# A change to a kernel

A Trainium2 kernel in raw Bass. Each change is traced through the code before it is run; then its result is given, and at the end why.

## The reference

~~~python
import numpy as np
import jax
import jax.numpy as jnp
def _softmax(x, axis=-1):
    return jax.nn.softmax(x, axis=axis)
def _gelu(x):
    return jax.nn.gelu(x, approximate=True)
def _silu(x):
    return jax.nn.silu(x)
def _sigmoid(x):
    return jax.nn.sigmoid(x)
def _layernorm(x, axis=-1, eps=1e-05):
    m = jnp.mean(x, axis=axis, keepdims=True)
    v = jnp.var(x, axis=axis, keepdims=True)
    return (x - m) / jnp.sqrt(v + eps)
def _scatter_add(tgt, idx, src, axis=0):
    return tgt.at[idx].add(src)
def _segment_sum(src, seg, n):
    return jax.ops.segment_sum(src, seg, n)
kernel_name = 'mk_conv_seq_d2_conv_nchw128_r2_b4e403'
def setup_inputs(seed: int=0):
    np.random.seed(seed)
    _w = jnp.asarray
    def _rec_inputs():
        import jax
        import jax.numpy as jnp
        _gk = jax.random.key(seed)
        x = -0.000125 + 0.9999 * jax.random.normal(jax.random.fold_in(_gk, 1), (16, 64, 64, 64), jnp.float32)
        return x
    x = _rec_inputs()
    def _L0_conv_setup():
        import jax, jax.numpy as jnp
        import numpy as np
        from jax import lax
        H_STEP = 1.0 / 3.0
        N_STEPS = 3
        def _conv(x, w):
            return lax.conv_general_dilated(x, w, window_strides=(1, 1), padding='SAME', dimension_numbers=('NCHW', 'OIHW', 'NCHW'))
        key = jax.random.key(seed)
        ks = jax.random.split(key, 5)
        B, C, H, W = (16, 64, 64, 64)
        fan_in = C * 9
        return {'x': jax.random.normal(ks[0], (B, C, H, W), dtype=jnp.float32), 'w1': jax.random.normal(ks[1], (C, C, 3, 3), dtype=jnp.float32) * (2.0 / fan_in) ** 0.5, 'b1': jax.random.normal(ks[2], (C,), dtype=jnp.float32) * 0.01, 'w2': jax.random.normal(ks[3], (C, C, 3, 3), dtype=jnp.float32) * (2.0 / fan_in) ** 0.5, 'b2': jax.random.normal(ks[4], (C,), dtype=jnp.float32) * 0.01}
    _L0_conv_all = _L0_conv_setup()
    _L0_conv_in = {k: v for k, v in _L0_conv_all.items() if k in ('w1', 'b1', 'w2', 'b2')}
    del _L0_conv_all
    def _L1_conv_setup():
        import jax, jax.numpy as jnp
        import numpy as np
        MIDC = 64
        HEADS = 8
        HEADC = MIDC // HEADS
        EPS = 1e-05
        def _ln(t, w, b):
            m = t.mean(-1, keepdims=True)
            s = jnp.std(t, axis=-1, ddof=1, keepdims=True)
            return w * ((t - m) / (s + EPS)) + b
        key = jax.random.key(seed)
        ks = jax.random.split(key, 8)
        B, C, H, W = (8, MIDC, 128, 128)
        s = 1.0 / np.sqrt(C)
        x = jax.random.normal(ks[0], (B, C, H, W), dtype=jnp.float32)
        qkv_w = jax.random.normal(ks[1], (3 * C, C), dtype=jnp.float32) * s
        o1_w = jax.random.normal(ks[2], (C, C), dtype=jnp.float32) * s
        o2_w = jax.random.normal(ks[3], (C, C), dtype=jnp.float32) * s
        kln_w = 1.0 + 0.1 * jax.random.normal(ks[4], (HEADS, 1, HEADC), dtype=jnp.float32)
        kln_b = 0.1 * jax.random.normal(ks[5], (HEADS, 1, HEADC), dtype=jnp.float32)
        vln_w = 1.0 + 0.1 * jax.random.normal(ks[6], (HEADS, 1, HEADC), dtype=jnp.float32)
        vln_b = 0.1 * jax.random.normal(ks[7], (HEADS, 1, HEADC), dtype=jnp.float32)
        return {'x': x, 'qkv_w': qkv_w, 'o1_w': o1_w, 'o2_w': o2_w, 'kln_w': kln_w, 'kln_b': kln_b, 'vln_w': vln_w, 'vln_b': vln_b}
    _L1_conv_all = _L1_conv_setup()
    _L1_conv_in = {k: v for k, v in _L1_conv_all.items() if k in ('qkv_w', 'o1_w', 'o2_w', 'kln_w', 'kln_b', 'vln_w', 'vln_b')}
    del _L1_conv_all
    return {'x': x, 'L0_conv_w1': _L0_conv_in['w1'], 'L0_conv_b1': _L0_conv_in['b1'], 'L0_conv_w2': _L0_conv_in['w2'], 'L0_conv_b2': _L0_conv_in['b2'], 'L1_conv_qkv_w': _L1_conv_in['qkv_w'], 'L1_conv_o1_w': _L1_conv_in['o1_w'], 'L1_conv_o2_w': _L1_conv_in['o2_w'], 'L1_conv_kln_w': _L1_conv_in['kln_w'], 'L1_conv_kln_b': _L1_conv_in['kln_b'], 'L1_conv_vln_w': _L1_conv_in['vln_w'], 'L1_conv_vln_b': _L1_conv_in['vln_b']}
def reference(x, L0_conv_w1, L0_conv_b1, L0_conv_w2, L0_conv_b2, L1_conv_qkv_w, L1_conv_o1_w, L1_conv_o2_w, L1_conv_kln_w, L1_conv_kln_b, L1_conv_vln_w, L1_conv_vln_b):
    import jax
    import jax.numpy as jnp
    def _L0_conv_ref(x, w1, b1, w2, b2):
        import jax, jax.numpy as jnp
        import numpy as np
        from jax import lax
        H_STEP = 1.0 / 3.0
        N_STEPS = 3
        def _conv(x, w):
            return lax.conv_general_dilated(x, w, window_strides=(1, 1), padding='SAME', dimension_numbers=('NCHW', 'OIHW', 'NCHW'))
        for _ in range(N_STEPS):
            t = jax.nn.relu(_conv(x, w1) + b1[None, :, None, None])
            x = x + H_STEP * (_conv(t, w2) + b2[None, :, None, None])
        return jax.nn.relu(x)
    def _L1_conv_ref(x, qkv_w, o1_w, o2_w, kln_w, kln_b, vln_w, vln_b):
        import jax, jax.numpy as jnp
        import numpy as np
        MIDC = 64
        HEADS = 8
        HEADC = MIDC // HEADS
        EPS = 1e-05
        def _ln(t, w, b):
            m = t.mean(-1, keepdims=True)
            s = jnp.std(t, axis=-1, ddof=1, keepdims=True)
            return w * ((t - m) / (s + EPS)) + b
        B, C, H, W = x.shape
        hc = C // HEADS
        N = H * W
        qkv = jnp.einsum('oc,bchw->bhwo', qkv_w, x)
        qkv = qkv.reshape(B, N, HEADS, 3 * hc).transpose(0, 2, 1, 3)
        q, k, v = jnp.split(qkv, 3, axis=-1)
        k = _ln(k, kln_w, kln_b)
        v = _ln(v, vln_w, vln_b)
        kv = jnp.einsum('bhnd,bhne->bhde', k, v) / N
        o = jnp.einsum('bhnd,bhde->bhne', q, kv)
        o = o.transpose(0, 2, 1, 3).reshape(B, H, W, C).transpose(0, 3, 1, 2)
        ret = o + x
        u = jnp.einsum('oc,bchw->bohw', o1_w, ret)
        u = jax.nn.gelu(u, approximate=False)
        u = jnp.einsum('oc,bchw->bohw', o2_w, u) + x
        return jax.nn.gelu(u, approximate=False)
    def _gn(v, G=32, eps=1e-05):
        B_, C_, H_, W_ = v.shape
        g = v.reshape(B_, G, C_ // G, H_, W_)
        m = jnp.mean(g, axis=(2, 3, 4), keepdims=True)
        s = jnp.var(g, axis=(2, 3, 4), keepdims=True)
        return ((g - m) / jnp.sqrt(s + eps)).reshape(v.shape)
    def _ln_c(v, eps=1e-06):
        m = jnp.mean(v, axis=1, keepdims=True)
        s = jnp.var(v, axis=1, keepdims=True)
        return (v - m) / jnp.sqrt(s + eps)
    def _ln_t(v, eps=1e-05):
        m = jnp.mean(v, axis=-1, keepdims=True)
        s = jnp.var(v, axis=-1, keepdims=True)
        return (v - m) / jnp.sqrt(s + eps)
    def _to_tokens(v):
        B_, C_, H_, W_ = v.shape
        return v.reshape(B_, C_, H_ * W_).transpose(0, 2, 1)
    def _from_tokens(t, like):
        B_, C_, H_, W_ = like.shape
        return t.transpose(0, 2, 1).reshape(B_, C_, H_, W_)
    x = _L0_conv_ref(x, L0_conv_w1, L0_conv_b1, L0_conv_w2, L0_conv_b2)
    x = _L1_conv_ref(x, L1_conv_qkv_w, L1_conv_o1_w, L1_conv_o2_w, L1_conv_kln_w, L1_conv_kln_b, L1_conv_vln_w, L1_conv_vln_b)
    return x
_drawn_inputs = setup_inputs
def setup_inputs(seed=0):
    import zlib
    import numpy as np
    out = dict(_drawn_inputs(seed))
    spreads = {}
    factors = {'L0_conv_b1': 8.0, 'L0_conv_b2': 8.0}
    for name, (base, spread) in spreads.items():
        noise = np.random.default_rng([zlib.crc32(name.encode()), seed]).standard_normal(out[name].shape)
        drawn = base * np.exp(spread * noise) if base else spread * noise
        out[name] = jnp.asarray(drawn.astype(out[name].dtype))
    for name, factor in factors.items():
        out[name] = (out[name] * factor).astype(out[name].dtype)
    return out
~~~

## The kernel

This version passes the check below. Parts that the changes do not touch are left out, as marked.

~~~python
import concourse.bass as bass
from concourse import mybir
from contextlib import ExitStack
F32 = mybir.dt.float32
ALU = mybir.AluOpType
ACT = mybir.ActivationFunctionType
AX = mybir.AxisListType
IMAGES, CH, ROWS, COLS = 16, 64, 64, 64
P = 2 * CH
PAIRS = IMAGES // 2
PADDED = COLS + 2
WIDE = 2 * PADDED
STEPS = 3
H_STEP = 1.0 / 3.0
K = 3
BANK = 512
BOTH = 2 * BANK
# ... lines 18 to 24 stand in the diff
SPAN = TILES * COLS
# ... lines 26 to 55 stand in the diff
    return [(kind, k) for k in numbers]
LATE = {
    1: steps(PIXELS, 0), 2: steps(PROJECT, 0) + steps(PIXELS, 1), 3: steps(PROJECT, 1), 4: steps(PROJECT, 2) + steps(PIXELS, 2),
# ... lines 59 to 68 left out
LAST = {
# ... lines 70 to 73 left out
    25: steps(PROJECT, 7) + steps(DEVIATION, 1),
    26: steps(INVERT, 1) + steps(NORMALISE, 4, 5) + steps(OUTER, 4),
    27: steps(NORMALISE, 6, 7) + steps(OUTER, 5, 6, 7) + steps(FOLD, 0, 1, 2, 3) + steps(UP, 0),
# ... lines 77 to 86 stand in the diff
    with ctx:
        def sb(name, shape):
            return ctx.enter_context(nc.sbuf_tensor(name, shape, F32))
        def sem(name):
            return ctx.enter_context(nc.semaphore(name))
        xs = [sb(f"xs{k}", [P, ROWS + 2, PADDED]) for k in range(X_RING)]
        t = sb("t", [P, SLOTS, 2, PADDED])
        v = [sb(f"v{k}", [P, TILES, 6, 2, PADDED]) for k in range(V_RING)]
        q = sb("q", [P, 4 * TILES, WIDE])
        eo = sb("eo", [P, TILES, 2, WIDE])
# ... lines 97 to 109 stand in the diff
        o2 = sb("o2", [P, CH])
        b1_col = sb("b1_col", [P, 1])
        b2_col = sb("b2_col", [P, 1])
# ... lines 113 to 131 left out
        kvw_mean = y[1][:, 64:64 + P // HD]
        g_first = m[:, 0, 0:K * CH]
# ... lines 134 to 140 stand in the diff
        head_ps = small_ps[0:CH, :, 192:192 + CH]
# ... lines 142 to 148 stand in the diff
        rest_in = sem("rest_in")
        zeroed = sem("zeroed")
        ident_made = sem("ident_made")
        pads_made = sem("pads_made")
        mask_made = sem("mask_made")
        transposed = sem("transposed")
        w1_copied = sem("w1_copied")
        rest_made = sem("rest_made")
        setup_step = sem("setup_step")
# ... lines 158 to 168 stand in the diff
        relu_done = sem("relu_done")
        proj_ready = sem("proj_ready")
        proj_taken = sem("proj_taken")
        squares_summed = sem("squares_summed")
        std_ready = sem("std_ready")
        std_eps = sem("std_eps")
        rstd_ready = sem("rstd_ready")
# ... lines 176 to 180 left out
        gelu_done = sem("gelu_done")
        down_ready = sem("down_ready")
        down_added = sem("down_added")
# ... lines 184 to 237 left out
        def _(pool):
# ... lines 239 to 241 left out
                                    base=0, pattern=[[-1, P]], channel_multiplier=1).then_inc(ident_made, 1)
            for tile in xs:
# ... lines 244 to 251 stand in the diff
            nc.gpsimd.affine_select(out=head_mask[:, :, :], in_=head_mask[:, :, :], compare_op=ALU.is_ge, fill=0.0,
                                    base=0, pattern=[[-HD, HEADS], [0, HD]], channel_multiplier=1).then_inc(zeroed, 1)
            pool.wait_ge(zeroed, 3)
            nc.gpsimd.affine_select(out=head_mask[:, :, :], in_=head_mask[:, :, :], compare_op=ALU.is_ge, fill=0.0,
                                    base=HD - 1, pattern=[[HD, HEADS], [0, HD]], channel_multiplier=-1
# ... lines 257 to 267 stand in the diff
            for copy in range(2):
                act.dma_start(w_raw[0][:, CH * K * K * copy:CH * K * K * (copy + 1)],
                              w1.rearrange("o c y x -> o (c y x)")).then_inc(w_in[0], 16)
            act.wait_ge(transposed, 1)
            nc.scalar.activation(w1_t.rearrange("p y o -> p (y o)"), w1_ps, ACT.Copy).then_inc(w1_copied, 1)
            act.wait_ge(biases_in, 16 * 4)
            act.wait_ge(pads_made, X_RING + 1)
            def drain_conv0(unit):
                n = NUMBER[unit]
# ... lines 277 to 283 stand in the diff
                if b == BLOCKS - 1:
                    for side in range(2):
                        here, there = slice(CH * side, CH * side + CH), slice(CH * (1 - side), CH * (1 - side) + CH)
# ... lines 287 to 296 stand in the diff
                    if part == 0 and half:
                        act.wait_ge(sums_made, half)
# ... lines 299 to 311 stand in the diff
                if kind == PIXELS:
                    if k % 2 == 0:
                        act.wait_ge(x_added[k // 2], 32 * (FIRST[a, STEPS - 1] + 1))
# ... lines 315 to 323 left out
                elif kind == RELU:
                    rows = two_halves(tile, k)
                    nc.scalar.activation(rows, rows, ACT.Relu).then_inc(relu_done, 1)
                elif kind == PROJECT:
                    use = 8 * a + k
                    act.wait_ge(proj_ready, use + 1)
                    if use >= 4:
# ... lines 331 to 342 stand in the diff
                    nc.scalar.activation(rstd[k][:, :, :], rstd[k][:, :, :], ACT.Sqrt,
                                         scale=1.0 / (HD - 1)).then_inc(std_ready, 1)
                elif kind == UP:
                    use = 4 * a + k
# ... lines 347 to 353 stand in the diff
                    act.wait_ge(down_added, use + 1)
                    nc.scalar.activation(y[k % 2][:, :], y[k % 2][:, :], ACT.Gelu).then_inc(y_ready, 1)
            for it, gap, unit, sub in GAPS:
                if unit and sub == 1:
                    if unit[0] == CONV0:
# ... lines 359 to 368 stand in the diff
            linked = 0
            def link(instruction):
                nonlocal linked
                linked += 1
                instruction.then_inc(setup_step, 1)
                dve.wait_ge(setup_step, linked)
            def transform_w():
# ... lines 376 to 387 left out
                for k, op in ((1, ALU.add), (2, ALU.subtract)):
                    link(vec.tensor_tensor(to[k], g_total, rows[1], op))
                    vec.tensor_scalar(to[k], to[k], -1.0 / 6, None, ALU.mult)
                link(vec.scalar_tensor_tensor(g_total, to[5], 4.0, g_first, ALU.mult, ALU.add))
                for k, factor in ((3, 2.0), (4, -2.0)):
# ... lines 393 to 398 stand in the diff
                dve.wait_ge(rest_in, 16 * REST_DMAS)
                dve.wait_ge(ident_made, 1)
                vec.tensor_scalar(k_affine[0:CH, :], ident[0:CH, 0:CH], ln_cols[:, 0:1], None, ALU.mult)
# ... lines 402 to 405 left out
                link(vec.tensor_scalar(kvw_mean, kvw_sum, 1.0 / HD, None, ALU.mult))
                link(vec.tensor_tensor(kvw.rearrange("p (h d) -> p h d", d=HD), heads,
                                       kvw_mean.rearrange("p (h a) -> p h a", a=1).broadcast_to([P, P // HD, HD]),
# ... lines 409 to 454 stand in the diff
                def tiles_of(plane):
                    return plane.rearrange("p (s c w) -> p s c w", s=2, w=COLS)
                dve.wait_ge(sums_made, half + 1)
# ... lines 458 to 461 left out
                dve.wait_ge(v_made, transformed)
                spare = eo.rearrange("p c r w -> p (c r w)")
                first, last = spare[:, 0:BANK], spare[:, BANK:BOTH]
                vec.scalar_tensor_tensor(first, c, 0.5, a, ALU.mult, ALU.add)
                vec.scalar_tensor_tensor(last, d, 4.0, b, ALU.mult, ALU.add).then_inc(ends_made, 1)
                dve.wait_ge(ends_made, half + 1)
# ... lines 468 to 474 stand in the diff
                    dve.wait_ge(proj_taken, 8 * a + k + 1)
                    vec.tensor_reduce(rstd[k // 4][:, k % 4, :],
                                      squares[k % 2].rearrange("p i (h d) -> p (i h) d", d=HD),
                                      AX.X, ALU.add).then_inc(squares_summed, 1)
                elif kind == INVERT:
                    dve.wait_ge(std_ready, 2 * a + k + 1)
                    vec.tensor_scalar(rstd[k][:, :, :], rstd[k][:, :, :], LN_EPS, None, ALU.add).then_inc(std_eps, 1)
                    dve.wait_ge(std_eps, 2 * a + k + 1)
                    vec.reciprocal(rstd[k][:, :, :], rstd[k][:, :, :]).then_inc(rstd_ready, 1)
                elif kind == NORMALISE:
                    dve.wait_ge(rstd_ready, 2 * a + k // 4 + 1)
                    rows = kv[:, k % 4, :, :, :, 0:CH].rearrange("p i j t (h d) -> p (i j t) h d", d=HD)
                    scale = rstd[k // 4][:, k % 4, :].rearrange("p (g h a) -> p g h a", h=HEADS, a=1)
                    vec.tensor_tensor(rows, rows, scale.broadcast_to([P, 2 * 4 * 2, HEADS, HD]), ALU.mult
                                      ).then_inc(normalised, 1)
                elif kind == OUTER and k == 7:
                    dve.wait_ge(outer_read, 8 * a + 8)
                    vec.tensor_copy(outer_sb[:, :, :], outer_ps).then_inc(small_taken, 1)
                elif kind == FOLD:
                    dve.wait_ge(small_ready, 4 * a + k + 1)
                    if k == 0:
                        vec.tensor_copy(half_affine, half_ps).then_inc(small_taken, 1)
                    elif k == 1:
                        for i in range(2):
                            last = vec.tensor_tensor(kv_head[0:CH, i, :], head_ps[:, i, :],
                                                     head_mask.rearrange("p h d -> p (h d)"), ALU.mult)
                        last.then_inc(small_taken, 1)
                    elif k == 2:
                        for i in range(2):
                            last = vec.tensor_tensor(mix[:, i, :], mix_ps[:, i, :], ident[0:CH, 0:CH], ALU.add)
                        last.then_inc(small_taken, 1)
                    else:
                        vec.tensor_copy(gw[:, :], gw_ps).then_inc(small_taken, 1)
                elif kind == DOWN:
                    use = 4 * a + k
                    dve.wait_ge(down_ready, use + 1)
                    if use >= 2:
# ... lines 512 to 536 stand in the diff
            def transpose_w1():
                pe.wait_ge(ident_made, 1)
                pe.wait_ge(w_in[0], 32)
                for tap in range(K * K):
                    last = nc.tensor.transpose(w1_ps[:, CH * tap:CH * tap + CH], w_raw[0][:, tap:2 * CH * K * K:K * K],
                                               ident[0:CH, 0:CH])
                last.then_inc(transposed, 1)
# ... lines 544 to 558 left out
            def convolve_conv0(unit, sub):
# ... lines 560 to 571 left out
                for tap in (range(0, 5), range(5, K * K))[sub]:
# ... lines 573 to 576 left out
                    for side, rows in enumerate((top, bottom)):
                        for p in range(2):
                            half = slice(CH * p, CH * p + CH)
                            last = mm(to[CH * side:CH * side + CH, BANK * p:BANK * p + BANK], w1_t[half, tap, :],
# ... lines 581 to 593 stand in the diff
                for j in range(2):
# ... lines 595 to 620 stand in the diff
                if kind == PROJECT:
# ... lines 622 to 625 left out
                    for j in range(4):
# ... lines 627 to 633 stand in the diff
                elif kind == OUTER:
# ... lines 635 to 654 left out
                elif kind == UP:
# ... lines 656 to 659 left out
                    for j in range(2):
# ... lines 661 to 667 stand in the diff
                    pe.wait_ge(gelu_done, 4 * a + k + 1)
                    ring_free(a, s)
# ... lines 670 to 676 stand in the diff
            pe.wait_ge(w1_copied, 1)
            for it, gap, unit, sub in GAPS:
# ... lines 679 to 691 stand in the diff
    import numpy as np
# ... lines 693 to 696 left out
    for name in _INS:
        a = np.ascontiguousarray(inputs[name])
        arrays[f"in_{name}"] = a
        args.append(nc.dram_tensor(f"in_{name}", a.shape, mybir.dt.from_np(a.dtype), kind="ExternalInput").ap())
    args.append(nc.dram_tensor("out", (IMAGES, CH, ROWS, COLS), F32, kind="ExternalOutput").ap())
# ... lines 702 to 704 left out
~~~

## The check

Each version is built for the chip and then run in the instruction-level simulator with its race detector on. The run must end, and the outputs must be finite and agree with the reference within bounds. A version can fail by a data race, a semaphore race, a deadlock, NaN or inf, wrong values, a read of memory that it has not written, or a refusal by the build. The simulator fills memory that was never written with NaN and refuses most reads of bytes that still belong to an earlier tile. The race detector takes semaphore waits and drains, with what follows from them, as order. Queue order serves between TensorE's matmuls and transposes, except in the row-tile case below; on another engine it does not order a compute instruction's write after an earlier compute instruction's read, whatever the distance. It also counts as data races, when nothing orders them, two engines on one PSUM bank and 32-partition quadrant, reads included; two matmuls from different row tiles of one tiling mode into one bank and quadrant; and two Pool instructions in which different Q7 cores both read or both write the same 16 partitions, the cores being counted from each operand's start partition. A wait on an engine's compute instruction covers its earlier compute instructions. Most reads of SBUF or PSUM bytes last written under another tensor's name are refused, padding included.

## Change 1, to the kernel above

~~~diff
--- before.py
+++ after.py
@@ -18,7 +18,7 @@
 HEADS, HD = 8, 8
 LN_EPS = 1e-5
 ONE = CH + 1
-X_RING, V_RING = 3, 3
+X_RING, V_RING = 3, 4
 BLOCKS, HALVES, PARTS = 4, 2, 3
 SLOTS = 36
 TILES = 4
@@ -26,30 +26,42 @@
 PLANES = (1, 2, 3, 4, 0, 5)
 CHUNK_ROWS = 8
 CHUNKS = ROWS // 2 // CHUNK_ROWS
-CONV0, CONV1 = "conv0", "conv1"
+CONV0, FAST0, CONV1 = "conv0", "fast0", "conv1"
+FAST = {(a, 1) for a in range(IMAGES // 2)}
 def phases(it):
     new, old = it, it - 1
-    both = [(CONV0, new, 0), (CONV1, old, 1), (CONV1, new, 0), (CONV0, old, 2), (CONV0, new, 1), (CONV1, old, 2)]
+    def first(a, s):
+        return (FAST0 if (a, s) in FAST else CONV0, a, s)
+    both = [first(new, 0), (CONV1, old, 1), (CONV1, new, 0), first(old, 2), first(new, 1), (CONV1, old, 2)]
     return [p if 0 <= p[1] < PAIRS else None for p in both]
 ITERATIONS = PAIRS + 2
 GAPS = []
 for _it in range(ITERATIONS):
     _gap = 0
     for _nth, _phase in enumerate(phases(_it)):
-        if _nth in (0, 3, 4):
+        if _nth in (0, 3, 4) and _phase and _phase[0] == FAST0:
+            for _u in range(2 * BLOCKS):
+                GAPS.append((_it, _gap + _u, (*_phase, _u) if _u < HALVES * PARTS else None, 1))
+            _gap += 2 * BLOCKS
+        elif _nth in (0, 3, 4):
             for _b in range(BLOCKS):
                 GAPS += [(_it, _gap + 2 * _b + _sub, _phase and (*_phase, _b), _sub) for _sub in range(2)]
             _gap += 2 * BLOCKS
         else:
             GAPS += [(_it, _gap + _u, _phase and (*_phase, _u), 1) for _u in range(HALVES * PARTS)]
             _gap += HALVES * PARTS
+GAP_COUNT = 3 * 2 * BLOCKS + 3 * HALVES * PARTS
 UNITS = [unit for _it, _gap, unit, sub in GAPS if unit and sub == 1]
 NUMBER = {unit: n for n, unit in enumerate(UNITS)}
-CONV0S = [u[:3] for u in UNITS if u[0] == CONV0 and u[3] == 0]
+CONV0S = [u[:3] for u in UNITS if u[0] != CONV1 and u[3] == 0]
 CONV1S = [u[:3] for u in UNITS if u[0] == CONV1 and u[3] == 0]
 assert [u[1:] for u in CONV0S] == [u[1:] for u in CONV1S]
 FIRST = {u[1:]: n for n, u in enumerate(CONV0S)}
-TRANSFORMS = {5: (0, 0), 10: (0, 1), 25: (3, 0), 27: (3, 1), 33: (4, 0), 38: (4, 1)}
+ENTRIES = [(*u[:3], u[3] // PARTS) for u in UNITS if u[0] != CONV0 and u[3] % PARTS == 0]
+ENTRY = {e: n for n, e in enumerate(ENTRIES)}
+FAST_HALVES = {e: n for n, e in enumerate(e for e in ENTRIES if e[0] == FAST0)}
+TRANSFORMS = {5: (2, 0, 0), 10: (2, 0, 1), 22: (4, 0, 0), 24: (4, 0, 1), 25: (5, 0, 0), 27: (5, 0, 1),
+              32: (1, 1, 0), 35: (1, 1, 1)}
 PIXELS, PROJECT, DEVIATION, INVERT, NORMALISE, OUTER, FOLD, UP, DOWN, FINISH, RELU = (
     "pixels", "project", "deviation", "invert", "normalise", "outer", "fold", "up", "down", "finish", "relu")
 def steps(kind, *numbers):
@@ -77,10 +89,42 @@
     36: steps(DOWN, 0) + steps(FINISH, 0), 37: steps(UP, 1), 38: steps(DOWN, 1) + steps(FINISH, 1),
     39: steps(UP, 2), 40: steps(DOWN, 2) + steps(FINISH, 2), 41: steps(UP, 3) + steps(DOWN, 3) + steps(FINISH, 3),
 }
+FINAL = {
+    41: steps(PIXELS, 0) + steps(PROJECT, 0, 1) + steps(PIXELS, 1),
+    42: (steps(PROJECT, 2, 3) + steps(PIXELS, 2) + steps(DEVIATION, 0) + steps(INVERT, 0) + steps(PIXELS, 3)
+         + steps(NORMALISE, 0) + steps(OUTER, 0) + steps(NORMALISE, 1) + steps(OUTER, 1) + steps(PROJECT, 4)
+         + steps(NORMALISE, 2) + steps(OUTER, 2) + steps(PROJECT, 5) + steps(NORMALISE, 3) + steps(OUTER, 3)
+         + steps(PROJECT, 6, 7) + steps(DEVIATION, 1) + steps(INVERT, 1) + steps(RELU, 0, 1)
+         + steps(NORMALISE, 4) + steps(OUTER, 4) + steps(NORMALISE, 5) + steps(OUTER, 5)
+         + steps(NORMALISE, 6) + steps(OUTER, 6) + steps(NORMALISE, 7) + steps(OUTER, 7)
+         + steps(FOLD, 0, 1, 2, 3) + steps(UP, 0, 1) + steps(DOWN, 0) + steps(FINISH, 0) + steps(UP, 2)
+         + steps(DOWN, 1) + steps(FINISH, 1) + steps(UP, 3) + steps(DOWN, 2) + steps(FINISH, 2)
+         + steps(DOWN, 3) + steps(FINISH, 3)),
+}
 def todo(it, gap):
-    table = LAST if it == PAIRS else LATE
-    return table.get(gap, []) if 0 <= it - 2 < PAIRS else []
-RING = [(it - 2, *s) for it, gap, _unit, _sub in GAPS for s in todo(it, gap) if s[0] in (PROJECT, UP, DOWN)]
+    found = []
+    if it <= PAIRS:
+        table = LAST if it == PAIRS else LATE
+        if it >= 2:
+            found += [(it - 2, s) for s in table.get(gap, [])]
+    if it >= PAIRS:
+        found += [(PAIRS - 1, s) for s in FINAL.get(GAP_COUNT * (it - PAIRS) + gap, [])]
+    return found
+RING, SLOT, BEFORE = [], {}, {}
+def prepare():
+    RING[:] = [(it, (a, *s)) for it, gap, _unit, _sub in GAPS for a, s in todo(it, gap) if s[0] in (PROJECT, UP, DOWN)]
+    last, late = {}, 0
+    for it, use in RING:
+        if it > PAIRS:
+            late += 1
+        SLOT[use] = late % 3
+        BEFORE[use] = last.get(late % 3)
+        last[late % 3] = use
+prepare()
+FILLS = {}
+for _n, (_it, _gap, _unit, _sub) in enumerate(GAPS):
+    if _unit and _unit[0] == FAST0 and _unit[3] % PARTS == PARTS - 1:
+        FILLS[GAPS[_n + 1][:2]] = (_unit, _unit[3] // PARTS)
 PROJECTED = (0, 1, 6, 7, 2, 3, 4, 5)
 def conv_attention_kernel(nc, x, w1, b1, w2, b2, qkv_w, o1_w, o2_w, kln_w, kln_b, vln_w, vln_b, out):
     ctx = ExitStack()
@@ -97,13 +141,14 @@
         m = sb("m", [P, 4, BANK])
         m_ends = [sb(f"m_ends{k}", [P, 2, BANK]) for k in range(2)]
         sums = sb("sums", [P, 4, BANK])
-        dx = [sb(f"dx{h}", [P, 2, 4 * TILES, PADDED]) for h in range(HALVES)]
+        dx = sb("dx", [P, 2, 4 * TILES, PADDED])
         kv = sb("kv", [P, 4, 2, 4, 2, ONE])
         rstd = [sb(f"rstd{h}", [P, 4, 2 * BANK // HD]) for h in range(2)]
         g = [sb(f"g{k}", [P, 2, BANK]) for k in range(2)]
         squares = g
         y = [sb(f"y{k}", [P, BOTH]) for k in range(2)]
         w1_t = sb("w1_t", [P, K * K, CH])
+        fw0 = sb("fw0", [P, 2, 6, K, CH])
         fw = sb("fw", [P, 6, K, CH])
         kvw = sb("kvw", [P, P])
         gw = sb("gw", [P, CH])
@@ -134,7 +179,7 @@
         g_total = m[:, 1, 0:K * CH]
         ps = ctx.enter_context(nc.psum_tensor("ps", [P, 8 * BANK], F32))
         conv_ps = [ps[:, BOTH * k:BOTH * (k + 1)] for k in range(2)]
-        ring_ps = ps[:, 2 * BOTH:3 * BOTH]
+        ring_ps = [ps[:, BOTH * k:BOTH * (k + 1)] for k in (2, 0, 1)]
         small_ps = ps[:, 3 * BOTH:4 * BOTH].rearrange("p (i c) -> p i c", i=2)
         outer_ps = small_ps[0:ONE, :, 0:ONE]
         half_ps = small_ps[0:ONE, :, 128:128 + CH]
@@ -142,7 +187,7 @@
         mix_ps = small_ps[0:CH, :, 256:256 + CH]
         gw_ps = small_ps[:, 0, 320:320 + CH]
         w1_ps = ps[:, 0:K * K * CH]
-        w2_ps = ring_ps[:, 0:K * K * CH]
+        w2_ps = ring_ps[0][:, 0:K * K * CH]
         rest_ps = small_ps[:, 1, :]
         w_in = [sem(f"w_in{k}") for k in range(2)]
         biases_in = sem("biases_in")
@@ -158,11 +203,14 @@
         weights_made = sem("weights_made")
         conv_ready = sem("conv_ready")
         drained = sem("drained")
-        t_read = sem("t_read")
+        steps_made = sem("steps_made")
+        weights0_made = sem("weights0_made")
+        halo_made = sem("halo_made")
+        t_made = sem("t_made")
         v_made = sem("v_made")
         sums_made = sem("sums_made")
         ends_made = sem("ends_made")
-        dx_made = sem("dx_made")
+        combined = sem("combined")
         x_added = [sem(f"x_added{h}") for h in range(HALVES)]
         x_loaded = [[sem(f"x_loaded{k}_{c}") for c in range(CHUNKS)] for k in range(X_RING)]
         pixels_made = sem("pixels_made")
@@ -244,8 +292,7 @@
                 nc.gpsimd.memset(tile[:, 0:ROWS + 2:ROWS + 1, :], 0.0)
                 nc.gpsimd.memset(tile[:, 1:ROWS + 1, 0:PADDED:PADDED - 1], 0.0).then_inc(pads_made, 1)
             nc.gpsimd.memset(t[:, 0:SLOTS, :, :], 0.0).then_inc(pads_made, 1)
-            for h in range(HALVES):
-                nc.gpsimd.memset(dx[h][:, :, :, 0:PADDED:PADDED - 1], 0.0).then_inc(pads_made, 1)
+            nc.gpsimd.memset(dx[:, :, :, 0:PADDED:PADDED - 1], 0.0).then_inc(pads_made, 1)
             nc.gpsimd.memset(kv[:, :, :, :, :, CH:ONE], 1.0).then_inc(pads_made, 1)
             nc.gpsimd.memset(head_mask[:, :, :], 1.0 / (ROWS * COLS)).then_inc(zeroed, 1)
             pool.wait_ge(zeroed, 2)
@@ -257,11 +304,11 @@
                                     ).then_inc(mask_made, 1)
             for n, (_conv, a, _s) in enumerate(CONV1S):
                 for h in range(HALVES):
-                    pool.wait_ge(dx_made, HALVES * n + h + 1)
+                    pool.wait_ge(combined, ENTRY[_conv, a, _s, h] + 1)
                     tile = xs[a % X_RING].rearrange("p r w -> p (r w)")
                     for side, row in enumerate((1 + 16 * h, 49 - 16 * h)):
                         nc.gpsimd.dma_start(tile[:, row * PADDED:(row + 16) * PADDED],
-                                            dx[h][:, side, :, :].rearrange("p r w -> p (r w)"),
+                                            dx[:, side, :, :].rearrange("p r w -> p (r w)"),
                                             accum_op=ALU.add).then_inc(x_added[h], 16)
         @block.scalar
         def _(act):
@@ -277,7 +324,7 @@
                 b, first = unit[3], FIRST[unit[1:3]]
                 act.wait_ge(conv_ready, n + 1)
                 if first:
-                    act.wait_ge(t_read, 4 * first - 2 if b == 0 else 4 * first)
+                    act.wait_ge(steps_made, 2 * ENTRY[(*CONV1S[first - 1], min(b, 1))] + 2)
                 at = conv_ps[n % 2].rearrange("p (i j w) -> p i j w", i=2, w=COLS)
                 to = t[:, 8 * b + 1:8 * b + 9, :, 1:COLS + 1].rearrange("p j i w -> p i j w")
                 main = nc.scalar.activation(to, at, ACT.Relu, bias=b1_col[:, :])
@@ -287,10 +334,23 @@
                         main = nc.scalar.activation(t[here, 8 * BLOCKS + 1, :, 1:COLS + 1], at[there, :, 7, :],
                                                     ACT.Relu, bias=b1_col[there, :])
                 main.then_inc(drained, 1)
-            def drain_conv1(unit):
+            def fill_t(unit, h):
+                entry = ENTRY[(*unit[:3], h)]
+                act.wait_ge(combined, entry + 1)
+                rows = t[:, 16 * h + 1:16 * h + 17, :, 1:COLS + 1].rearrange("p j i w -> p (j i) w")
+                if h == HALVES - 1:
+                    for side in range(2):
+                        here, there = slice(CH * side, CH * side + CH), slice(CH * (1 - side), CH * (1 - side) + CH)
+                        last = nc.scalar.activation(t[here, 8 * BLOCKS + 1, :, 1:COLS + 1],
+                                                    t[there, 8 * BLOCKS, :, 1:COLS + 1], ACT.Relu, bias=b1_col[there, :])
+                    last.then_inc(halo_made, 1)
+                    act.wait_ge(halo_made, FAST_HALVES[(*unit[:3], h)] // 2 + 1)
+                nc.scalar.activation(rows, rows, ACT.Relu, bias=b1_col[:, :]).then_inc(t_made, 1)
+            def drain_products(unit):
                 n = NUMBER[unit]
                 h, part = unit[3] // PARTS, unit[3] % PARTS
-                half = HALVES * FIRST[unit[1:3]] + h
+                half = ENTRY[(*unit[:3], h)]
+                scale = H_STEP if unit[0] == CONV1 else 1.0
                 act.wait_ge(conv_ready, n + 1)
                 at = conv_ps[n % 2].rearrange("p (s k e) -> p k s e", s=2, k=2)
                 if part < 2:
@@ -299,13 +359,13 @@
                     to = m[:, 2 * part:2 * part + 2, :].rearrange("p k (s e) -> p k s e", s=2)
                 else:
                     if half >= 2:
-                        act.wait_ge(dx_made, half - 1)
+                        act.wait_ge(combined, half - 1)
                     to = m_ends[half % 2].rearrange("p k (s e) -> p k s e", s=2)
-                if part == 0:
+                if part == 0 and unit[0] == CONV1:
                     nc.scalar.activation(to[:, 0], at[:, 0], ACT.Identity, bias=b2_third[:, :], scale=H_STEP)
                     nc.scalar.activation(to[:, 1], at[:, 1], ACT.Copy, scale=H_STEP).then_inc(drained, 1)
                 else:
-                    nc.scalar.activation(to, at, ACT.Copy, scale=H_STEP).then_inc(drained, 1)
+                    nc.scalar.activation(to, at, ACT.Copy, scale=scale).then_inc(drained, 1)
             def attention(a, s):
                 kind, k = s
                 tile = xs[a % X_RING]
@@ -331,12 +391,12 @@
                         act.wait_ge(outer_read, use - 3)
                     nc.scalar.activation(
                         kv[:, k % 4, :, :, :, 0:CH].rearrange("p i j t c -> p (i j t) c"),
-                        ring_ps.rearrange("p (g c) -> p g c", c=CH), ACT.Copy)
+                        ring_ps[SLOT[a, *s]].rearrange("p (g c) -> p g c", c=CH), ACT.Copy)
                     if use >= 2:
                         act.wait_ge(squares_summed, use - 1)
                     if k < 2 and a:
                         act.wait_ge(down_ready, 4 * a)
-                    nc.scalar.activation(squares[k % 2].rearrange("p i c -> p (i c)"), ring_ps, ACT.Square
+                    nc.scalar.activation(squares[k % 2].rearrange("p i c -> p (i c)"), ring_ps[SLOT[a, *s]], ACT.Square
                                          ).then_inc(proj_taken, 1)
                 elif kind == DEVIATION:
                     act.wait_ge(squares_summed, 8 * a + 4 * k + 4)
@@ -347,7 +407,7 @@
                     act.wait_ge(up_ready, use + 1)
                     if use >= 2:
                         act.wait_ge(down_ready, use - 1)
-                    nc.scalar.activation(g[k % 2].rearrange("p i c -> p (i c)"), ring_ps, ACT.Gelu
+                    nc.scalar.activation(g[k % 2].rearrange("p i c -> p (i c)"), ring_ps[SLOT[a, *s]], ACT.Gelu
                                          ).then_inc(gelu_done, 1)
                 elif kind == FINISH:
                     use = 4 * a + k
@@ -359,10 +419,12 @@
                         drain_conv0(unit)
                     else:
                         if NUMBER[unit] == NUMBER[CONV1S[0] + (0,)]:
-                            act.wait_ge(weights_made, 1)
-                        drain_conv1(unit)
-                for s in todo(it, gap):
-                    attention(it - 2, s)
+                            act.wait_ge(weights0_made, 1)
+                        drain_products(unit)
+                if (it, gap) in FILLS:
+                    fill_t(*FILLS[it, gap])
+                for a, s in todo(it, gap):
+                    attention(a, s)
         @block.vector
         def _(dve):
             vec = nc.vector
@@ -393,6 +455,22 @@
                     link(vec.scalar_tensor_tensor(to[k], rows[1], factor, g_total, ALU.mult, ALU.add))
                     last = vec.tensor_scalar(to[k], to[k], 1.0 / 12, None, ALU.mult)
                 last.then_inc(weights_made, 1)
+            def transform_w1():
+                given = w1_t.rearrange("p (y x) o -> p y (x o)", y=K)
+                total = sums[:, 0, 0:K * CH]
+                for side, (near, far) in enumerate(((0, 2), (2, 0))):
+                    to = [fw0[:, side, k, :, :].rearrange("p x o -> p (x o)") for k in range(6)]
+                    vec.tensor_copy(to[5], given[:, far, :])
+                    vec.tensor_scalar(to[0], given[:, near, :], 0.25, None, ALU.mult)
+                    link(vec.tensor_tensor(total, given[:, 0, :], given[:, 2, :], ALU.add))
+                    for k, op in ((1, ALU.add), (2, ALU.subtract)):
+                        link(vec.tensor_tensor(to[k], total, given[:, 1, :], op))
+                        vec.tensor_scalar(to[k], to[k], -1.0 / 6, None, ALU.mult)
+                    link(vec.scalar_tensor_tensor(total, given[:, far, :], 4.0, given[:, near, :], ALU.mult, ALU.add))
+                    for k, factor in ((3, 2.0), (4, -2.0)):
+                        link(vec.scalar_tensor_tensor(to[k], given[:, 1, :], factor, total, ALU.mult, ALU.add))
+                        last = vec.tensor_scalar(to[k], to[k], 1.0 / 12, None, ALU.mult)
+                last.then_inc(weights0_made, 1)
             def make_rest():
                 vec.memset(kv_head[CH:ONE, :, :], 0.0)
                 vec.memset(q_w[CH:ONE, :], 0.0)
@@ -409,46 +487,86 @@
                                        ALU.subtract))
                 vec.tensor_copy(o2[:, :], rest_ps[:, P:P + CH])
                 vec.tensor_copy(o1_t[:, :], rest_ps[0:CH, P + CH:P + 2 * CH]).then_inc(rest_made, 1)
-            def transform_t(unit, h, combined):
-                half = HALVES * FIRST[unit[1:3]] + h
+            def steps_of_t(source, h, combines):
                 at = 16 * h
-                dve.wait_ge(drained, NUMBER[unit] + 1)
+                if source in FAST:
+                    dve.wait_ge(t_made, FAST_HALVES[FAST0, *source, h] + 1)
+                else:
+                    dve.wait_ge(drained, NUMBER[CONV0, *source, BLOCKS - HALVES + h] + 1)
+                rows = t.rearrange("p s i w -> p s (i w)")
+                vec.tensor_tensor(q[:, :, :], rows[:, at + 2:at + 18, :], rows[:, at:at + 16, :], ALU.subtract
+                                  ).then_inc(steps_made, 1)
+                centre, ahead = (rows[:, at + k:at + k + 16, :].rearrange("p (c r) w -> p c r w", r=4)[:, :, 0:2, :]
+                                 for k in (1, 3))
+                if combines:
+                    dve.wait_ge(combined, combines)
+                vec.scalar_tensor_tensor(eo[:, :, :, :], centre, -4.0, ahead, ALU.mult, ALU.add
+                                         ).then_inc(steps_made, 1)
+            def steps_of_x(a, s, h, combines):
+                at = 16 * h
+                tile = xs[a % X_RING]
+                if h == 0 and s == 0:
+                    for c in range(CHUNKS):
+                        dve.wait_ge(x_loaded[a % X_RING][c], 64 * (a // X_RING + 1))
+                elif h == 0:
+                    for k in range(HALVES):
+                        dve.wait_ge(x_added[k], 32 * (FIRST[a, s - 1] + 1))
+                to = q.rearrange("p r (i w) -> p r i w", i=2)
+                vec.tensor_tensor(to[:, :, 0, :], tile[:, at + 2:at + 18, :], tile[:, at:at + 16, :], ALU.subtract)
+                far = ROWS + 1 - at
+                vec.tensor_tensor(to[:, :, 1, :], tile[:, far - 2:far - 18:-1, :], tile[:, far:far - 16:-1, :],
+                                  ALU.subtract).then_inc(steps_made, 1)
+                if combines:
+                    dve.wait_ge(combined, combines)
+                to = eo.rearrange("p c r (i w) -> p c r i w", i=2)
+                centre, ahead = (tile[:, at + k:at + k + 16, :].rearrange("p (c r) w -> p c r w", r=4)[:, :, 0:2, :]
+                                 for k in (1, 3))
+                vec.scalar_tensor_tensor(to[:, :, :, 0, :].rearrange("p c r w -> p (c r) w"), centre, -4.0, ahead,
+                                         ALU.mult, ALU.add)
+                for r in range(2):
+                    centre, ahead = (tile[:, far - k - r:far - k - r - 13:-4, :] for k in (1, 3))
+                    last = vec.scalar_tensor_tensor(to[:, :, r, 1, :], centre, -4.0, ahead, ALU.mult, ALU.add)
+                last.then_inc(steps_made, 1)
+            def transform(phase, h, combines):
+                half = ENTRY[(*phase, h)]
                 if half:
                     dve.wait_ge(v_made, half)
-                rows = t.rearrange("p s i w -> p s (i w)")
-                vec.tensor_tensor(q[:, :, :], rows[:, at + 2:at + 18, :], rows[:, at:at + 16, :], ALU.subtract
-                                  ).then_inc(t_read, 1)
-                centre, ahead = (rows[:, at + k:at + k + 16, :].rearrange("p (c r) w -> p c r w", r=4)[:, :, 0:2, :]
-                                 for k in (1, 3))
-                if combined:
-                    dve.wait_ge(dx_made, combined)
-                vec.scalar_tensor_tensor(eo[:, :, :, :], centre, -4.0, ahead, ALU.mult, ALU.add).then_inc(t_read, 1)
+                if phase[0] == FAST0:
+                    steps_of_x(*phase[1:], h, combines)
+                else:
+                    steps_of_t(phase[1:], h, combines)
                 step = q.rearrange("p (c r) w -> p c r w", r=4)
                 if half >= V_RING:
-                    done = CONV1S[(half - V_RING) // HALVES] + (PARTS * ((half - V_RING) % HALVES) + PARTS - 1,)
+                    *before, side = ENTRIES[half - V_RING]
+                    done = (*before, PARTS * side + PARTS - 1)
                     dve.wait_ge(conv_ready, NUMBER[done] + 1)
                 to = v[half % V_RING].rearrange("p c k i w -> p c k (i w)")
-                dve.wait_ge(t_read, 2 * half + 1)
+                dve.wait_ge(steps_made, 2 * half + 1)
                 vec.scalar_tensor_tensor(to[:, :, 2], step[:, :, 1], 2.0, step[:, :, 2], ALU.mult, ALU.add)
                 vec.scalar_tensor_tensor(to[:, :, 3], step[:, :, 1], -2.0, step[:, :, 2], ALU.mult, ALU.add)
                 vec.scalar_tensor_tensor(to[:, :, 4:6], step[:, :, 0:2], -4.0, step[:, :, 2:4], ALU.mult, ALU.add)
-                dve.wait_ge(t_read, 2 * half + 2)
+                dve.wait_ge(steps_made, 2 * half + 2)
                 vec.tensor_tensor(to[:, :, 0], eo[:, :, 1, :], eo[:, :, 0, :], ALU.add)
                 vec.tensor_tensor(to[:, :, 1], eo[:, :, 1, :], eo[:, :, 0, :], ALU.subtract).then_inc(v_made, 1)
             def combine_m(unit, h, transformed):
                 n = FIRST[unit[1:3]]
-                half = HALVES * n + h
+                half = ENTRY[(*unit[:3], h)]
                 if half:
-                    dve.wait_ge(dx_made, half)
+                    dve.wait_ge(combined, half)
                 dve.wait_ge(drained, NUMBER[unit])
                 vec.tensor_tensor(sums[:, 0:2, :], m[:, 0:4:2, :], m[:, 1:4:2, :], ALU.add)
                 vec.tensor_tensor(sums[:, 2:4, :], m[:, 0:4:2, :], m[:, 1:4:2, :], ALU.subtract
                                   ).then_inc(sums_made, 1)
                 a, c, b, d = (sums[:, k, :] for k in range(4))
-                if n:
-                    dve.wait_ge(x_added[h], 32 * n)
+                if unit[0] == CONV1 and n + h:
+                    dve.wait_ge(x_added[1 - h], 32 * (n + h))
+                elif unit[0] == FAST0 and n:
+                    dve.wait_ge(steps_made, 2 * ENTRY[(*CONV1S[n - 1], 1)] + 2)
                 def rows_of(k):
-                    flat = dx[h].rearrange("p s r w -> p (s r w)")
+                    if unit[0] == FAST0:
+                        slot = 16 * h + 1 + k
+                        return t[:, slot:slot + 13:4, :, 1:COLS + 1].rearrange("p c i w -> p i c w")
+                    flat = dx.rearrange("p s r w -> p (s r w)")
                     side = 4 * TILES * PADDED + (3 - 2 * k) * PADDED
                     return bass.AP(tensor=flat.tensor, offset=flat.offset + k * PADDED + 1,
                                    ap=[list(flat.ap[0]), [side, 2], [4 * PADDED, TILES], [1, COLS]])
@@ -468,7 +586,7 @@
                 dve.wait_ge(drained, NUMBER[unit] + 1)
                 ends = m_ends[half % 2]
                 vec.tensor_tensor(rows_of(0), tiles_of(first), tiles_of(ends[:, 0, :]), ALU.add)
-                vec.tensor_tensor(rows_of(3), tiles_of(last), tiles_of(ends[:, 1, :]), ALU.add).then_inc(dx_made, 1)
+                vec.tensor_tensor(rows_of(3), tiles_of(last), tiles_of(ends[:, 1, :]), ALU.add).then_inc(combined, 1)
             def attention(a, s):
                 kind, k = s
                 if kind == PROJECT:
@@ -512,25 +630,26 @@
                         dve.wait_ge(stored[use % 2], 32 * (use // 2))
                     rows = xs[a % X_RING][:, 1 + 16 * k:17 + 16 * k, 1:COLS + 1]
                     vec.tensor_tensor(y[k % 2].rearrange("p (r w) -> p r w", w=COLS),
-                                      ring_ps.rearrange("p (r w) -> p r w", w=COLS), rows, ALU.add
+                                      ring_ps[SLOT[a, *s]].rearrange("p (r w) -> p r w", w=COLS), rows, ALU.add
                                       ).then_inc(down_added, 1)
-            dve.wait_ge(pads_made, X_RING + 4)
+            dve.wait_ge(pads_made, X_RING + 3)
             transform_w()
-            transformed = combined = 0
+            transformed = combines = 0
             for it, gap, unit, sub in GAPS:
-                if gap in TRANSFORMS and phases(it)[TRANSFORMS[gap][0]]:
-                    nth, h = TRANSFORMS[gap]
-                    transform_t((*phases(it)[nth], BLOCKS - HALVES + h), h, combined)
+                if gap in TRANSFORMS and phases(it + TRANSFORMS[gap][1])[TRANSFORMS[gap][0]]:
+                    nth, later, h = TRANSFORMS[gap]
+                    transform(phases(it + later)[nth], h, combines)
                     transformed += 1
                 if unit and sub == 1:
-                    if unit[0] == CONV1 and unit[3] % PARTS == PARTS - 1:
+                    if unit[0] != CONV0 and unit[3] % PARTS == PARTS - 1:
                         combine_m(unit, unit[3] // PARTS, transformed)
-                        combined += 1
+                        combines += 1
                 if (it, gap) == (0, 2 * BLOCKS - 1):
                     dve.wait_ge(mask_made, 1)
                     make_rest()
-                for s in todo(it, gap):
-                    attention(it - 2, s)
+                    transform_w1()
+                for a, s in todo(it, gap):
+                    attention(a, s)
         @block.tensor
         def _(pe):
             mm = nc.tensor.matmul
@@ -581,13 +700,14 @@
                                       tile[half, rows, c:c + COLS], start=tap == 0, stop=tap == K * K - 1)
                 if sub == 1:
                     last.then_inc(conv_ready, 1)
-            def convolve_conv1(unit):
+            def convolve_products(unit):
                 _conv, a, s, k = unit
                 h, part = k // PARTS, k % PARTS
-                half = HALVES * FIRST[a, s] + h
+                half = ENTRY[_conv, a, s, h]
                 if part == 0:
                     if half == 0:
                         pe.wait_ge(weights_made, 1)
+                        pe.wait_ge(weights0_made, 1)
                     pe.wait_ge(v_made, half + 1)
                 bank_free(unit)
                 to = conv_ps[NUMBER[unit] % 2]
@@ -595,26 +715,32 @@
                     place = 2 * part + j
                     product = PLANES[place]
                     for c in range(K):
+                        flags = {"start": c == 0, "stop": c == K - 1}
                         for i in range(2):
                             for side in range(2):
-                                rows = slice(CH * side, CH * side + CH)
-                                tiles = slice(0, TILES) if side == 0 else slice(TILES - 1, None, -1)
-                                at = BANK * side + SPAN * j
-                                last = mm(to[CH * i:CH * i + CH, at:at + SPAN], fw[rows, product, c, :],
-                                          v[half % V_RING][rows, tiles, place, i, c:c + COLS],
-                                          start=c == 0, stop=c == K - 1)
+                                if _conv == CONV1:
+                                    rows = slice(CH * side, CH * side + CH)
+                                    tiles = slice(0, TILES) if side == 0 else slice(TILES - 1, None, -1)
+                                    at = BANK * side + SPAN * j
+                                    last = mm(to[CH * i:CH * i + CH, at:at + SPAN], fw[rows, product, c, :],
+                                              v[half % V_RING][rows, tiles, place, i, c:c + COLS], **flags)
+                                else:
+                                    rows = slice(CH * side, CH * side + CH)
+                                    at = BANK * side + SPAN * j
+                                    last = mm(to[CH * i:CH * i + CH, at:at + SPAN], fw0[rows, i, product, c, :],
+                                              v[half % V_RING][rows, :, place, i, c:c + COLS], **flags)
                 last.then_inc(conv_ready, 1)
             def ring_free(a, s):
-                r = RING.index((a, *s))
-                if r == 0:
-                    return
-                b, kind, k = RING[r - 1]
-                if kind == PROJECT:
-                    pe.wait_ge(proj_taken, 8 * b + k + 1)
-                elif kind == UP:
-                    pe.wait_ge(gelu_done, 4 * b + k + 1)
-                else:
-                    pe.wait_ge(down_added, 4 * b + k + 1)
+                if BEFORE[a, *s]:
+                    b, kind, k = BEFORE[a, *s]
+                    if kind == PROJECT:
+                        pe.wait_ge(proj_taken, 8 * b + k + 1)
+                    elif kind == UP:
+                        pe.wait_ge(gelu_done, 4 * b + k + 1)
+                    else:
+                        pe.wait_ge(down_added, 4 * b + k + 1)
+                elif SLOT[a, *s]:
+                    pe.wait_ge(drained, len(UNITS))
             def attention(a, s):
                 kind, k = s
                 tile = xs[a % X_RING]
@@ -627,7 +753,7 @@
                         for p in range(2):
                             half = slice(CH * p, CH * p + CH)
                             at = BANK * p + P * j
-                            last = mm(ring_ps[:, at:at + P],
+                            last = mm(ring_ps[SLOT[a, *s]][:, at:at + P],
                                       pixels[k // 2 % 2][half, BANK * (k % 2) + P * j:BANK * (k % 2) + P * j + P],
                                       kvw[half, :], start=True, stop=True)
                     last.then_inc(proj_ready, 1)
@@ -661,7 +787,7 @@
                         rows = slice(1 + 16 * k + 8 * j, 9 + 16 * k + 8 * j)
                         for p in range(2):
                             half = slice(CH * p, CH * p + CH)
-                            last = mm(ring_ps[CH * j:CH * j + CH, BANK * p:BANK * p + BANK], gw[half, :],
+                            last = mm(ring_ps[SLOT[a, *s]][CH * j:CH * j + CH, BANK * p:BANK * p + BANK], gw[half, :],
                                       tile[half, rows, 1:COLS + 1], start=True, stop=True)
                     last.then_inc(up_ready, 1)
                 elif kind == DOWN:
@@ -670,7 +796,7 @@
                     for i in range(2):
                         for j in range(2):
                             half = slice(CH * j, CH * j + CH)
-                            last = mm(ring_ps[CH * i:CH * i + CH, BANK * j:BANK * j + BANK], o2[half, :],
+                            last = mm(ring_ps[SLOT[a, *s]][CH * i:CH * i + CH, BANK * j:BANK * j + BANK], o2[half, :],
                                       g[k % 2][half, i, :], start=True, stop=True)
                     last.then_inc(down_ready, 1)
             transpose_w1()
@@ -679,13 +805,13 @@
                 if unit and unit[0] == CONV0:
                     convolve_conv0(unit, sub)
                 elif unit:
-                    convolve_conv1(unit)
+                    convolve_products(unit)
                 if (it, gap) == (0, 1):
                     transpose_w2()
                 if (it, gap) == (0, 3):
                     transpose_rest()
-                for s in todo(it, gap):
-                    attention(it - 2, s)
+                for a, s in todo(it, gap):
+                    attention(a, s)
 _INS = ["x", "L0_conv_w1", "L0_conv_b1", "L0_conv_w2", "L0_conv_b2", "L1_conv_qkv_w", "L1_conv_o1_w", "L1_conv_o2_w",
         "L1_conv_kln_w", "L1_conv_kln_b", "L1_conv_vln_w", "L1_conv_vln_b"]
 def kernel(**inputs):
~~~

### Trace

1. Hunks in order:
- Constants: `V_RING` 3 to 4; new `FAST0` phase for step 1 of every pair; GAPS, `ENTRY`, `FAST_HALVES` and `TRANSFORMS` rebuilt.
- `FINAL`, `todo`, `SLOT`, `BEFORE`, `FILLS`: tail schedule, ring of three PSUM places.
- Buffers: `dx` becomes one tile, `fw0` added, `ring_ps` becomes a list.
- Semaphores: `steps_made`, `weights0_made`, `halo_made`, `t_made`, `combined`; `t_read` and `dx_made` go.
- Pool: one `dx` pad memset; DMA waits on `combined`.
- Scalar: `drain_conv0` wait, `fill_t`, `drain_products`, `ring_ps[SLOT]`.
- Vector: `transform_w1`, `steps_of_t`, `steps_of_x`, `transform`, `combine_m` writing `t`.
- Tensor: `convolve_products`, `ring_free`, ring operands.

2. Space. Change in bytes per partition: `v` +4*6*2*66*4 = 12,672; `dx` -8,448; `fw0` +2*6*3*64*4 = 9,216; net +13,440. Printed tensors after the change: xs 52,272, t 19,008, v 50,688, q 8,448, eo 4,224, m, m_ends and sums 24,576, dx 8,448, kv 16,640, rstd 4,096, g and y 16,384, w1_t 2,304, fw0 9,216, fw 4,608, kvw, gw and o2 1,024, columns 8. The sum is 221,944. That is under the active 229,376 bytes but above the roughly 208 KiB that the Trainium skill's SBUF page leaves after the default descriptor scratch. Lines 113 to 131 and the construction of `nc` are left out, so neither the full total nor the reserve can be formed. A refusal stays possible, unproved.

3. Gap numbers. Phases start at gaps 0, 8, 14, 20, 28 and 36; `GAP_COUNT` is 24 + 18 = 42. FAST0 is phase 4, with units 0..5 at gaps 28..33 and None at 34, 35. Transforms run in the order phase 2 (5, 10), phase 4 (22, 24), phase 5 (25, 27), next iteration's phase 1 (32, 35). `ENTRIES` follows the units: CONV1(old,1), CONV1(new,0), FAST0(new,1), CONV1(old,2), then the next CONV1(new,1). The orders agree, so `v_made` counts match.

4. Does the v ring stall? The transform at gap 32 needs entry half-4, which is FAST0 half 0, whose last product is at gap 30. The one at 35 needs FAST0 half 1, done at gap 33. Both producers precede on the tensor queue; no cycle here.

5. `transform_w1` reads `w1_t` written by Scalar. At (0, 7) Vector has already passed `dve.wait_ge(drained, NUMBER[CONV0, *source, BLOCKS - HALVES + h] + 1)` at gap 5; that drain follows the `w1_t` copy on Scalar, and a wait on an engine's compute instruction covers its earlier compute instructions. `total` is rewritten only after linked readers. Closed; Tensor waits `weights0_made` before its first product.

6. One `dx`. Half 0 of CONV1 number n waits `x_added[1] >= 32n`; half 1 waits `x_added[0] >= 32(n+1)`. Each names the DMA pair that read `dx` last. Closed by `x_added[1 - h], 32 * (n + h)`.

7. `steps_of_x` indices. h=0: far = 65, rows 63..48 and 65..50; h=1: far = 49, rows 47..32 and 49..34. All lie in 0..65. i=0 walks from the top and i=1 from the bottom, with `fw0[rows, i, ...]` holding reversed taps for i=1. The output partition is the row side and the bank is the image, which `rows_of` puts into `t[..., i, ...]`. This fits CONV0's layout.

8. Overwriting `t`. The combine of FAST0 (1,1) in iteration 1 waits `steps_made` for `CONV1S[n - 1]` = (0,2), half 1. That transform was issued at gap 27, before the combine at gap 30. No deadlock and the old readers are done.

9. Reading `t` after FAST0. `rows_of` uses `slot = 16 * h + 1 + k`, step 4, four tiles: half 0 writes slots 1..16, half 1 slots 17..32. `fill_t` applies bias and relu to `16 * h + 1:16 * h + 17`, again 1..16 for h=0, and increments `t_made` once. The halo, slot 33, comes with h=1.

10. What does the next transform read for h=0? `rows[:, at + 2:at + 18, :]` with at = 0 is slots 2..17. Row 15 of `q` is slot 17 minus slot 15. It becomes step 3 of tile 3, and `to[:, :, 4:6] = -4 * step[0:2] + step[2:4]` carries it into plane 5. So slot 17 is needed for output slot 16.

11. Is slot 17 ready? The CONV0 branch waits for block 2 (slots 17..24) when h=0. The FAST branch waits only `t_made, FAST_HALVES[FAST0, *source, h] + 1`, which for pair 0, h=0 is 1: the fill of slots 1..16 alone. On Vector this transform is at gap 32, while the combine that first writes slot 17 is at gap 33 (unit 5) and its relu fill at gap 34. Slot 17 therefore cannot be new.

12. What does it hold? In iteration 0 it holds step 0's activations of pair 0, drained by block 2 of CONV0 (0,0). In iteration 1 it holds those of CONV0 (0,2), another pair and step. The data is written, finite and under the name `t`, so neither a NaN nor an unwritten read follows.

13. Is it also a race? The stale writer was waited for through `drained` by earlier Vector transforms. The later overwrite by the combine comes after `dve.wait_ge(steps_made, 2 * half + 1)` inside the transform, which waits for the `q` instruction that read slot 17. Every access is ordered; the order itself is wrong.

14. Effect. For every image, step 1's second convolution gets a wrong neighbour row at output slot 16 of both sides, image rows 15 and 48. The third step and the attention spread it. The stale row is an activation of full size from another step, so the error is far above rounding.

15. Half 1 reads slots 16..33, all filled by then, halo included, since Scalar's fill follows the halo and `halo_made` wait. The halo reads slot 32 before relu and applies bias and relu once. Closed.

16. Tail. `late` counts only it > 8; slots 1 and 2 are the conv places, and their first users wait `drained, len(UNITS)`. Iteration 9 has no units, so that total is reachable; later users wait on `BEFORE`. Closed for the printed lines.

17. Weighing. Step 11 is certain on every schedule: a missing neighbour row, fully ordered, giving finite wrong outputs. The one thing that could come earlier is a space refusal from step 2, which rests on lines left out. The forecast is wrong values.

Verdict before the run: it gives wrong values (chance of passing: 4 in 100).

### Result

The version gave wrong values.

~~~text
output 0 (16, 64, 64, 64): relative error 3.494e-02 (under 2e-2 is asked for); farthest at (14, 0, 15, 29): 0.9500066041946411 for 3.3961915969848633
~~~

## Trying a fix

Steps 10 to 12 already found the fault: slot 17 is stale when half 0 is transformed at gap 32. The message's relative error 3.494e-02, against 2e-2, is farthest at image 14, channel 0, row 15, column 29; row 15 is the output row that step 14 names. The repair must put both the transform and its wait behind the second fill.

~~~diff
--- before.py
+++ after.py
@@ -62,5 +62,5 @@
 FAST_HALVES = {e: n for n, e in enumerate(e for e in ENTRIES if e[0] == FAST0)}
 TRANSFORMS = {5: (2, 0, 0), 10: (2, 0, 1), 22: (4, 0, 0), 24: (4, 0, 1), 25: (5, 0, 0), 27: (5, 0, 1),
-              32: (1, 1, 0), 35: (1, 1, 1)}
+              34: (1, 1, 0), 35: (1, 1, 1)}
 PIXELS, PROJECT, DEVIATION, INVERT, NORMALISE, OUTER, FOLD, UP, DOWN, FINISH, RELU = (
     "pixels", "project", "deviation", "invert", "normalise", "outer", "fold", "up", "down", "finish", "relu")
@@ -491,5 +491,5 @@
                 at = 16 * h
                 if source in FAST:
-                    dve.wait_ge(t_made, FAST_HALVES[FAST0, *source, h] + 1)
+                    dve.wait_ge(t_made, FAST_HALVES[FAST0, *source, HALVES - 1] + 1)
                 else:
                     dve.wait_ge(drained, NUMBER[CONV0, *source, BLOCKS - HALVES + h] + 1)
~~~

Vector now issues the half 1 combine at gap 33 before waiting at gap 34 for its fill, so slot 17 is new and no cycle closes between Vector and Scalar. The entry order, the `v_made` counts and the space stay as they were, and both needed `v` slots are free by gap 33. The remaining risk is another numerical error that the stale row hid, or a dependence in the left-out table entries; both look small. Chance of passing: 91 in 100.

The patched version passed the check.

The run confirms that the stale row alone put the version past the bound; the patched version was not run on a chip. The patch cures the fault and keeps the change whole. It gives up the transform of half 0 ahead of the half 1 combine, which could not be correct while the half is transformed as a whole and the half 1 combine and fill write slot 17. The two hunks passed together; neither was tested alone.

## Why change 1 failed

The deciding rule comes from the code: a half must wait for every slot it reads, and the instruction that waits must stand behind whatever the awaited fill needs from the same engine. Before the change the wait on `drained` named block 2, which writes slots 17 to 24, so half 0 was covered. A chip would be harmed too, since the code orders these accesses with stale data.

The trace in hindsight. The trace's forecast of wrong values was right, and step 11 decided it. Step 4 is too wide in "which is FAST0 half 0": that holds in iterations 1 to 7, but in iteration 0 the transform is entry 4 and `ENTRIES[half - V_RING]` is entry 0, CONV1 of (0, 0), half 0. The gap-35 claim, "needs FAST0 half 1", likewise becomes entry 1 there. Both finish earlier, so the conclusion stands. Step 2's refusal doubt rested on left-out lines and is settled, since the version built and ran to a compared output.

To carry over. When a stage is switched to another producer that completes in parts, list every slot the consumer's stencil reads outside its own part, and check that both the wait and the issue place cover the producer of the last one.
